# A change to a kernel

A Trainium2 kernel in raw Bass. Each change is traced through the code before it is run; then its result is given, and at the end why.

## The inputs

From the reference program:

~~~python
kernel_name = 'mk_seq_preln_d2_jaxref_r8_9fd5c4'
~~~

The reference program's inputs, by name, type and shape:

~~~text
L0_attn_hidden_states: float32 [1, 1024, 256]
L0_attn_w_qkv: float32 [256, 8192]
L0_attn_w_z: float32 [256, 4096]
L0_attn_w_b: float32 [256, 32]
L0_attn_w_a: float32 [256, 32]
L0_attn_conv_w: float32 [8192, 4]
L0_attn_dt_bias: float32 [32]
L0_attn_A_log: float32 [32]
L0_attn_norm_gamma: float32 [128]
L0_attn_w_out: float32 [4096, 256]
L0_ffn_W1: float32 [512, 256]
L0_ffn_b1: float32 [512]
L0_ffn_W2: float32 [512, 512]
L0_ffn_b2: float32 [512]
L0_ffn_W3: float32 [256, 512]
L0_ffn_b3: float32 [256]
L1_attn_Wq: float32 [256, 256]
L1_attn_bq: float32 [256]
L1_attn_Wk: float32 [256, 256]
L1_attn_bk: float32 [256]
L1_attn_Wv: float32 [256, 256]
L1_attn_bv: float32 [256]
L1_attn_Wo: float32 [256, 256]
L1_attn_bo: float32 [256]
L1_ffn_w_norm: float32 [256]
L1_ffn_w_router: float32 [256, 32]
L1_ffn_w_gate: float32 [32, 256, 176]
L1_ffn_w_up: float32 [32, 256, 176]
L1_ffn_w_down: float32 [32, 176, 256]
L1_ffn_sw_gate: float32 [256, 704]
L1_ffn_sw_up: float32 [256, 704]
L1_ffn_sw_down: float32 [704, 256]
L1_ffn_w_shared_gate: float32 [256, 1]
~~~

## The kernel

This version passes the check below. Parts that the changes do not touch are left out, as marked.

~~~python
from contextlib import ExitStack
import concourse.bass as bass
from concourse import mybir
ALU = mybir.AluOpType
ACT = mybir.ActivationFunctionType
AX_X = mybir.AxisListType.X
F32 = mybir.dt.float32
U32 = mybir.dt.uint32
P = 128
T = 1024
D = 256
KD = D // P
# ... lines 13 to 15 left out
class Alloc:
    psum_banks = None
    def __init__(self, nc, stack, stage, outer=None):
        self.nc, self.stack, self.stage, self.outer = nc, stack, stage, outer
        self.next_bank = 0
        self.sems = []
    def sb(self, name, shape, dtype=F32):
        return self.stack.enter_context(self.nc.sbuf_tensor(f"{self.stage}_{name}", shape, dtype))
    def psum(self, shape):
        first = self.next_bank
        self.next_bank += -(-int(shape[1] * (shape[2] if len(shape) > 2 else 1)) // 512)
        ap = self.psum_banks[:, first:self.next_bank].rearrange("p a b -> p (a b)")
        return ap.rearrange("p (a b) -> p a b", b=shape[2]) if len(shape) > 2 else ap
    def sem(self, name, stage=None):
        stage = stage or self.stage
        if self.outer:
            return self.outer.sem(name, stage)
        self.sems.append(self.stack.enter_context(self.nc.semaphore(f"{stage}_{name}")))
        return self.sems[-1]
    def clear_sems(self):
        with self.nc.Block() as block:
            @block.gpsimd
            def _(pool):
                for s in self.sems:
                    pool.sem_clear(s)
def bc_mid(ap, n):
    p, m = ap.shape
    return ap.unsqueeze(1).to_broadcast([p, n, m])
def bc_last(ap, n):
    p, m = ap.shape
    return ap.unsqueeze(2).to_broadcast([p, m, n])
def layernorm_transposed(nc, a, x, hT, ident, eps, prefetch=None, rms_weight=None, weight_ready=None, xn=None):
# ... lines 48 to 61 left out
    with nc.Block() as block:
# ... lines 63 to 67 left out
        def _(dve):
# ... lines 69 to 94 left out
            for u in range(4):
                dve.wait_ge(s_flip, u + 1)
                kd, half = u // 2, u % 2
                out = hT[:, kd, half * 512:(half + 1) * 512]
                src = flip[u][:].rearrange("p a b -> p (a b)")
                dve.tensor_copy(out, src).then_inc(s_ht, 1)
# ... lines 101 to 111 left out
        def _(pe):
            for u in range(4):
                kd, half = u // 2, u % 2
# ... lines 115 to 119 left out
HK = 16
HD = 2
C = NT
IT = C * HD
# ... lines 124 to 126 left out
G_, NGAM, GAM, TAIL, GAMC, BETA = range(6)
NQ = 6
STEPS = range(HK + 2)
INVERT = range(0, HK)
# ... lines 131 to 133 left out
class Uses:
    def __init__(self, sem, names, steps, before=0):
        self.sem, self.names = sem, names if callable(names) else (lambda h: names)
# ... lines 137 to 141 left out
    def base(self, h):
        return self.start[h]
    def done(self, h, name):
        return self.start[h] + list(self.names(h)).index(name) + 1
    def end(self, h):
        return self.start[h + 1]
    def ahead(self, h, name):
        return self.done(h, name) - 1
QUANTA = [(c, part) for c in range(C) for part in range(3) if (c, part) != (0, 0)]
NQUANTA = len(QUANTA)
PLAN = [
    [("z0", 0)],
    [("p0", None)],
    [("k0", 1), ("p1", None)],
# ... lines 156 to 164 stand in the diff
    [("p5", None), ("flip0", 0)],
    [("norm_k", 1), ("u6a", 3), ("u6b", 0)],
    [("attn0", 1), ("flip1", 2), ("y7_0", 0)],
    [("z3", 1)],
# ... lines 169 to 176 left out
BANK = {name: b for row in PLAN for name, b in row}
# ... lines 178 to 193 left out
def gated_delta(nc, x, hT, consts, d):
    with ExitStack() as stack:
        a = Alloc(nc, stack, "gdn")
        with ExitStack() as inner:
            layernorm_transposed(nc, Alloc(nc, inner, "norm1", a), x, hT, consts["ident"], EPS_LN)
        coef = a.sb("coef", [P, NQ, HK, IT])
        conv_w = a.sb("conv_w", [P, HK, 4, 4])
        gamma = a.sb("gamma", [P, 1])
        powers = a.sb("powers", [P, 2 * C])
# ... lines 203 to 211 stand in the diff
        a = Alloc(nc, stack, "gate", outer)
        w_ba = a.sb("w_ba", [P, KD, 64])
        dt_b = a.sb("dt_b", [P, 32])
        a_log = a.sb("a_log", [P, 32])
# ... lines 216 to 222 left out
        sp = a.sb("sp", [P, C, 32])
        g = a.sb("g", [P, C, 32])
        tot = a.sb("tot", [P, HK * IT])
        diff = a.sb("diff", [P, HK * IT])
        acc = a.psum([P, C, 64])
        cum = a.psum([P, 512])
        total = a.psum([P, 512])
# ... lines 230 to 235 stand in the diff
        s_in = [a.sem(f"in{i}") for i in range(5)]
        s_mm, s_v, s_a, s_cum = a.sem("mm"), a.sem("vector_step"), a.sem("scalar_step"), a.sem("cum")
        def by_head(ap):
            return ap.rearrange("p c (h e) -> p h c e", e=HD)
        def q(k):
            return coef[:, k].rearrange("p h i -> p (h i)")
        def q4(k):
            return coef[:, k].rearrange("p h (c e) -> p h c e", e=HD)
        with nc.Block() as block:
            @block.sync
            def _(sp_):
                sp_.dma_start(w_ba[:], d["w_ba"]).then_inc(s_in[0], 16)
                sp_.dma_start(dt_b[:], d["dt_bias"].to_broadcast([P, 32])).then_inc(s_in[1], 16)
                sp_.dma_start(a_log[:], d["A_log"].to_broadcast([P, 32])).then_inc(s_in[2], 16)
                sp_.dma_start(conv_w[:], d["conv_w"]).then_inc(s_in[3], 16)
                sp_.dma_start(gamma[:], d["gamma"]).then_inc(s_in[4], 16)
                sp_.wait_ge(s_bt, 1)
                sp_.dma_start(beta_dram.rearrange("(half p) t -> p half t", p=P), beta_t[:]).then_inc(s_bstore, 16)
                sp_.wait_ge(s_bstore, 16)
                by_block = beta_dram.rearrange("(h e c) (b i) -> e (c b) h i", e=HD, c=C, i=BLK)
                for e in range(HD):
# ... lines 257 to 265 stand in the diff
                pool.memset(powers[:, C:2 * C], -0.5)
                pool.memset(minus_half[:], -0.5)
            @block.tensor
            def _(pe):
                pe.wait_ge(s_in[0], 16)
                for c in range(C):
                    for kd in range(KD):
                        ins = pe.matmul(acc[:, c], hT[:, kd, c * P:(c + 1) * P], w_ba[:, kd],
# ... lines 274 to 276 left out
                rows = beta_by_e[:].rearrange("p h e c -> p (h e c)")
                for half in range(2):
                    ins = pe.transpose(turned[:, half], rows[:, half * P:(half + 1) * P], consts["ident"][:])
                ins.then_inc(s_turned, 1)
# ... lines 281 to 286 stand in the diff
                act.activation(neg_rate[:], a_log[:], ACT.Exp).then_inc(s_a, 1)
                act.wait_ge(s_v, 2)
                act.activation(e_b[:], ba[:, :, 0:32], ACT.Exp, scale=-1.0).then_inc(s_a, 1)
                act.wait_ge(s_v, 4)
                act.activation(l1[:], ay[:], ACT.Exp, scale=-1.0).then_inc(s_a, 1)
                act.wait_ge(s_v, 7)
                act.activation(ay[:], l1[:], ACT.Ln).then_inc(s_a, 1)
                act.wait_ge(s_v, 11)
                act.wait_ge(s_cum, 2)
                act.activation(q(GAM), diff[:], ACT.Exp).then_inc(s_a, 1)
                act.activation(q(GAMC), tot[:], ACT.Exp).then_inc(s_a, 1)
                act.wait_ge(s_v, 13)
                act.activation(q(TAIL), tot[:], ACT.Exp).then_inc(s_a, 1)
            @block.vector
            def _(dve):
                dve.memset(ones[:], 1.0).then_inc(s_v, 1)
                dve.wait_ge(s_mm, 1)
                dve.tensor_copy(ba[:], acc[:]).then_inc(s_v, 1)
                dve.wait_ge(s_in[1], 16)
                dve.wait_ge(s_v, 2)
                dve.tensor_tensor(y[:], ba[:, :, 32:64], bc_mid(dt_b[:], C), ALU.add).then_inc(s_v, 1)
                dve.wait_ge(s_v, 3)
                dve.scalar_tensor_tensor(ay[:], y[:], -1.0, y[:], ALU.mult, ALU.max).then_inc(s_v, 1)
                dve.wait_ge(s_a, 2)
                dve.tensor_scalar(e_b[:], e_b[:], 1.0, None, ALU.add).then_inc(s_v, 1)
                dve.wait_ge(s_v, 5)
                dve.reciprocal(q4(BETA), by_head(e_b[:])).then_inc(s_v, 1)
                dve.wait_ge(s_v, 6)
                dve.tensor_copy(beta_by_e[:], q4(BETA).rearrange("p h c e -> p h e c")).then_inc(s_beta, 1)
                dve.wait_ge(s_a, 3)
                dve.tensor_scalar(l1[:], l1[:], 1.0, None, ALU.add).then_inc(s_v, 1)
                dve.wait_ge(s_a, 4)
                dve.scalar_tensor_tensor(sp[:], y[:], 0.0, ay[:], ALU.max, ALU.add).then_inc(s_v, 1)
                dve.wait_ge(s_v, 8)
                dve.scalar_tensor_tensor(g[:], sp[:], -1.0, bc_mid(neg_rate[:], C), ALU.mult, ALU.mult).then_inc(s_v, 1)
                dve.wait_ge(s_v, 9)
                dve.tensor_copy(q4(G_), by_head(g[:])).then_inc(s_v, 1)
                dve.wait_ge(s_turned, 1)
                dve.tensor_copy(beta_t[:], turned[:, 0:2]).then_inc(s_bt, 1)
# ... lines 326 to 338 stand in the diff
    y = [a.sb(f"y{j}", [P, T]) for j in range(4)]
    kT = [a.sb(f"kT{i}", [P, T]) for i in range(3)]
    qT = [a.sb(f"qT{i}", [P, T]) for i in range(2)]
    k_tok = [a.sb(f"k_tok{i}", [P, C, P]) for i in range(2)]
    v_s = [a.sb(f"v_s{i}", [P, IT, P]) for i in range(2)]
    k_norm, q_norm = a.sb("k_norm", [P, C]), a.sb("q_norm", [P, C])
    k_root = a.sb("k_root", [P, C])
# ... lines 346 to 352 stand in the diff
    XT = a.sb("XT", [P, BLK // 2, BLK])
    tmp = a.sb("tmp", [P, BLK // 2, BLK])
    own_row = a.sb("own_row", [P, BLK // 2, BLK])
    nd = a.sb("nd", [P, BLK])
    rnd = a.sb("rnd", [P, BLK])
    cb = a.sb("cb", [P, BLK])
    Xh = a.sb("Xh", [P, IT, HALF])
    Y6, Y7 = tmp, Xh
    Uf = [a.sb(f"Uf{i}", [P, IT, P]) for i in range(2)]
    At = [a.sb(f"At{i}", [P, IT, P]) for i in range(2)]
    kd = nc.dram_tensor("kk_blocks", (C, NB, BLK, BLK), F32, kind="Internal").ap()
# ... lines 364 to 377 left out
    bank = [a.psum([P, 4, P]) for i in range(4)]
# ... lines 379 to 383 left out
    def per_head(sem, *names, before=0, steps=INVERT):
        return Uses(a.sem(sem), names, steps, before)
    full = [Uses(a.sem(f"bank{b}_full"), lambda h, b=b: bank_plan(h, b), STEPS) for b in range(4)]
    free = [Uses(a.sem(f"bank{b}_free"), lambda h, b=b: bank_plan(h, b), STEPS) for b in range(4)]
# ... lines 388 to 392 left out
    og_ready = per_head("og_ready", *[f"og{c}" for c in range(C)], steps=SCAN)
    sq_ready = per_head("squares_summed", *[f"sq{c}{e}" for c in range(C) for e in range(HD)], steps=SCAN)
    pair_full = per_head("pair_full", "0", "1", "2", "3", before=4, steps=AHEAD)
    pair_base = per_head("pair_base_written", "0", "1", "2", "3", before=4, steps=AHEAD)
    conv_done = per_head("conv_tap_done", *[f"{j}{t}" for j in range(4) for t in range(3)], before=12, steps=AHEAD)
    w_in_ready = per_head("w_in_loaded", "w", before=1, steps=AHEAD)
    w_z_ready = per_head("w_z_loaded", "w", steps=SCAN)
    w_o_ready = per_head("w_o_loaded", "w", steps=FINISH)
    k_ready = per_head("keys_ready", "k", "sk", before=2, steps=AHEAD)
# ... lines 402 to 408 stand in the diff
    cb_step = per_head("block_scale_step", "nd", "rnd", "cb")
    solve_step = per_head("solve_step", "scale", "init", *[f"{o}{j}" for j in range(BLK - 1) for o in "ma"])
    xd_stored = per_head("inverse_blocks_stored", "0", "1")
    u_loaded = per_head("inverse_blocks_loaded", "0", "1", "2", "3")
    xh_ready = per_head("inverse_blocks_turned", "0", "1", "2")
    x10_ready = per_head("x10_written", "it")
    uf_ready = per_head("inverse_decayed", "0", "1")
    tail_dve = Uses(a.sem("tail_vector"), ["rqs", "rq2", "var0", "var", "fac", "ogn0", "ogn1", "ogn2", "ogn3"], FINISH)
    tail_pow = per_head("tail_pow", "it", steps=FINISH)
    s_const, s_own = a.sem("constants_ready"), a.sem("own_row_loaded")
    s_first_kk, s_first_kneg, s_first_norm, s_first_sum = (a.sem(n) for n in ("first_kk", "first_kneg", "first_norm", "first_norm_read"))
    def flat(ap):
        return ap.rearrange("p a b -> p (a b)")
    def wait(eng, use, value, times=1):
        if value > 0:
            eng.wait_ge(use.sem, value * times)
    with nc.Block() as block:
        @block.sync
        def _(sp):
            def weights(name, use, h, tile):
                sp.dma_start(tile[:], d[name][h]).then_inc(use.sem, 16)
            def key_blocks(h):
                wait(sp, blk_loaded, blk_loaded.base(h), 16)
                for b in range(NB):
                    r = slice(BLK * b, BLK * (b + 1))
                    sp.dma_start(kd[:, b].rearrange("c i j -> i c j"), kneg[h % 2][r, :, r]).then_inc(kd_stored.sem, 16)
                wait(sp, xd_stored, xd_stored.base(h), 16)
                sp.wait_ge(kd_stored.sem, kd_stored.end(h) * 16)
# ... lines 437 to 442 stand in the diff
            weights("w_in", w_in_ready, 1, w_in)
            sp.wait_ge(s_first_kneg, 2)
# ... lines 445 to 450 stand in the diff
                    wait(sp, a_full, a_full.base(h))
                    sp.wait_ge(solve_step.sem, solve_step.end(h))
                    wait(sp, u_loaded, u_loaded.base(h), 16)
                    for s in range(2):
                        sp.dma_start(xd[:, :, :, s].rearrange("k b n i -> (k b) n i"), XT[64 * s:64 * s + 64]).then_inc(xd_stored.sem, 16)
                    sp.wait_ge(xd_stored.sem, xd_stored.end(h) * 16)
                    for b in range(NB):
                        r = slice(BLK * b, BLK * (b + 1))
                        sp.dma_start(Uf[h % 2][r, :, r], xd[:, b].rearrange("k n s i -> (n s) k i")).then_inc(u_loaded.sem, 16)
                if h in AHEAD:
                    for name in ("kk0", "kk1"):
                        sp.wait_ge(free[BANK[name]].sem, free[BANK[name]].done(h, name))
                    key_blocks(h + 1)
                if h in SCAN and h < HK:
# ... lines 465 to 470 stand in the diff
                    sp.wait_ge(full[BANK["out3"]].sem, full[BANK["out3"]].done(h, "out3"))
                    weights("w_o", w_o_ready, h - 1, w_o)
        @block.tensor
        def _(pe):
            def project(u, out):
                j, half = u // 2, u % 2
                for kd_ in range(KD):
                    ins = pe.matmul(out[:, half * 512:(half + 1) * 512], w_in[:, kd_, j * P:(j + 1) * P],
                                    hT[:, kd_, half * 512:(half + 1) * 512], start=kd_ == 0, stop=kd_ == KD - 1)
# ... lines 480 to 490 left out
            def scan_quantum(h, c, part):
                old, cs = (h - 1) % 2, slice(c * P, (c + 1) * P)
                if part == 0:
                    pe.wait_ge(a_free.sem, a_free.ahead(h, f"ks{c}"))
                    pe.matmul(flat(bank_a[:, 0:2]), kT[(h - 1) % 3][:, cs], flat(S[:]), start=True, stop=True).then_inc(a_full.sem, 1)
                    pe.wait_ge(b_free.sem, b_free.ahead(h, f"qs{c}"))
                    pe.matmul(flat(bank_b[:, 0:2]), qT[old][:, cs], flat(S[:]), start=True, stop=True).then_inc(b_full.sem, 1)
                elif part == 1:
                    if c % 4 == 0:
                        pe.wait_ge(uf_ready.sem, uf_ready.base(h) - 1 + c // 4)
                    wait(pe, a_free, a_free.ahead(h, f"tx{c}"))
# ... lines 502 to 505 left out
                else:
                    pe.wait_ge(a_free.sem, a_free.done(h, f"tx{c}"))
                    wait(pe, b_free, b_free.ahead(h, f"o{c}"))
# ... lines 509 to 511 left out
                    if c < C - 1:
                        pe.wait_ge(dt_ready.sem, dt_ready.done(h, f"dt{c}"))
                        pe.matmul(flat(bank_a[:, 0:2]), k_tok[old][:, c], flat(Dt[:]), start=True, stop=True).then_inc(a_full.sem, 1)
            def product(h, name):
                u = int(name[-1]) if name[-1].isdigit() else 0
                par = h % 2
                if name.startswith("p"):
                    if u == 0:
                        pe.wait_ge(w_in_ready.sem, w_in_ready.done(h, "w") * 16)
                    if u % 2 == 0:
                        pe.wait_ge(conv_done.sem, conv_done.ahead(h, f"{u // 2}0"))
# ... lines 523 to 527 left out
                elif name == "k0":
                    pe.wait_ge(k_ready.sem, k_ready.base(h) - 1)
                elif name == "kk0":
                    pe.wait_ge(k_ready.sem, k_ready.done(h, "k"))
                elif name == "norm_k":
                    pe.wait_ge(k_ready.sem, k_ready.done(h, "sk"))
                elif name == "norm_q":
# ... lines 535 to 542 stand in the diff
                    pe.wait_ge(w_o_ready.sem, w_o_ready.done(h, "w") * 16)
                    for k in range(4):
                        pe.wait_ge(free[BANK[f"flip{k}"]].sem, free[BANK[f"flip{k}"]].done(h, f"flip{k}"))
                elif name == "y6a":
                    pe.wait_ge(xh_ready.sem, xh_ready.end(h))
                    pe.wait_ge(free[BANK["y6b"]].sem, free[BANK["y6b"]].ahead(h, "y6b"))
                elif name == "u6a":
                    pe.wait_ge(free[BANK["u6b"]].sem, free[BANK["u6b"]].ahead(h, "u6b"))
                elif name == "y7_0":
# ... lines 552 to 558 stand in the diff
                        c = 2 * u + j
                        for k in range(KD):
                            ins = pe.matmul(flat(bank[b][:, 2 * j:2 * j + 2]), hT[:, k, c * P:(c + 1) * P], w_z[:, k],
                                            start=k == 0, stop=k == KD - 1)
# ... lines 563 to 570 stand in the diff
                    for j in range(4):
                        ins = pe.transpose(bank[b][:, j], kT[h % 3][:, (4 * u + j) * P:(4 * u + j + 1) * P], ident[:])
                    ins.then_inc(full[b].sem, 1)
                elif name.startswith("v"):
                    for j in range(4):
                        c, e = 2 * u + j // 2, j % 2
                        ins = pe.transpose(bank[b][:, j], y[2 + e][:, c * P:(c + 1) * P], ident[:])
                    ins.then_inc(full[b].sem, 1)
                elif name.startswith("flip"):
                    for i in range(4):
                        ins = pe.transpose(bank[b][:, i], og[par][:, 4 * u + i], ident[:])
                    ins.then_inc(full[b].sem, 1)
                elif name.startswith("out"):
# ... lines 584 to 588 left out
                    ins.then_inc(full[b].sem, 1)
                elif name.startswith("attn"):
# ... lines 591 to 593 left out
                    ins.then_inc(full[b].sem, 1)
                elif name == "y6a":
# ... lines 596 to 600 left out
                    ia.then_inc(full[ba].sem, 1)
                    ib.then_inc(full[bb].sem, 1)
                elif name == "u6a":
# ... lines 604 to 610 left out
                    ib.then_inc(full[bb].sem, 1)
                    ia.then_inc(full[ba].sem, 1)
                elif name.startswith("y7"):
# ... lines 614 to 616 left out
                    ins.then_inc(full[b].sem, 1)
                elif name.startswith("u7"):
# ... lines 619 to 623 left out
                    ins.then_inc(full[b].sem, 1)
# ... lines 625 to 644 left out
        def _(act):
            def conv_base(j, head, out, fulls):
                act.wait_ge(pair_full.sem, fulls)
                act.activation(y[j][:], out, ACT.Copy, scale=conv_w[:, head, j, 3:4]).then_inc(pair_base.sem, 1)
# ... lines 649 to 651 left out
            def key_squares(h, before):
                act.wait_ge(k_ready.sem, before)
# ... lines 654 to 670 left out
            def squares(h, c):
# ... lines 672 to 674 left out
                for e in range(HD):
                    wait(act, sq_ready, sq_ready.ahead(h, f"sq{c}{e}"))
                    act.activation(junk[:], og[(h - 1) % 2][:, c * HD + e], ACT.Square,
                                   accum_out=ms[:, c * HD + e:c * HD + e + 1]).then_inc(sq_ready.sem, 1)
# ... lines 679 to 684 stand in the diff
                        if j == 1:
                            act.wait_ge(full[BANK["norm_q"]].sem, full[BANK["norm_q"]].done(h, "norm_q"))
                        elif j >= 2:
# ... lines 688 to 694 stand in the diff
                    if u == 0:
                        wait(act, og_ready, og_ready.base(h))
# ... lines 697 to 706 stand in the diff
                    act.activation(flat(Y6[32:64]), flat(bank[b][:])[32:64], ACT.Copy).then_inc(free[b].sem, 1)
                elif name == "y6b":
                    act.activation(flat(Y6[96:128]), flat(bank[b][:])[96:128], ACT.Copy).then_inc(free[b].sem, 1)
                elif name == "u6a":
                    mine = flat(bank[b][:]).rearrange("p (i n) -> p i n", n=BLK)
                    act.activation(Xh[32:64, :, 0:32], mine[32:64], ACT.Copy).then_inc(x10_ready.sem, 1)
                    act.activation(Uf[par][0:32, :, 32:64], mine[0:32], ACT.Copy).then_inc(free[b].sem, 1)
                elif name == "u6b":
                    mine = flat(bank[b][:]).rearrange("p (i n) -> p i n", n=BLK)
                    act.activation(Uf[par][64:96, :, 96:128], mine[64:96], ACT.Copy).then_inc(free[b].sem, 1)
                elif name.startswith("y7"):
                    act.activation(flat(Y7[64:128, 8 * u:8 * u + 8]), flat(bank[b][:])[64:128], ACT.Copy).then_inc(free[b].sem, 1)
                elif name.startswith("u7"):
                    mine = flat(bank[b][:]).rearrange("p (e c n) -> p e c n", e=HD, n=HALF)
                    dst = Uf[par][:].rearrange("p (e c) i -> p e c i", e=HD)
                    act.activation(dst[0:64, :, 4 * u:4 * u + 4, 64:128], mine[0:64], ACT.Copy).then_inc(free[b].sem, 1)
            def activations(h, k):
                if h in INVERT:
                    conv = conv_done.base(h)
                    if k == 0:
                        act.wait_ge(conv_done.sem, conv - 6)
                        wait(act, b_full, b_full.base(h))
# ... lines 729 to 735 left out
                if h in AHEAD:
                    if k == AT["keys"]:
                        wait(act, a_full, a_full.base(h))
# ... lines 739 to 745 left out
            for u in range(2):
                act.wait_ge(s_first_kk, u + 1)
                act.activation(flat(kneg[0][:, 4 * u:4 * u + 4]), pair[:, 512 * u:512 * u + 512], ACT.Copy, scale=-1.0).then_inc(s_first_kneg, 1)
# ... lines 749 to 758 left out
        def _(dve):
# ... lines 760 to 767 left out
            def scan_quantum(h, c, part):
# ... lines 769 to 778 left out
                else:
# ... lines 780 to 794 left out
                    if c == 0:
                        for k in range(4):
                            b = BANK[f"flip{k}"]
                            if h - 1 in FINISH:
                                dve.wait_ge(full[b].sem, full[b].done(h - 1, f"flip{k}"))
                        dve.tensor_copy(mine, bank_b[:, 0:2]).then_inc(b_free.sem, 1)
                    else:
                        dve.tensor_tensor(mine, bank_b[:, 0:2], O1[:], ALU.add).then_inc(b_free.sem, 1)
                    dve.wait_ge(b_free.sem, b_free.done(h, f"o{c}"))
                    dve.tensor_tensor(mine, mine, gate, ALU.mult).then_inc(og_ready.sem, 1)
            def block_scales(h):
                dve.wait_ge(blk_loaded.sem, blk_loaded.end(h) * 16)
                wait(dve, solve_step, solve_step.base(h))
                diag = flat(A0[:])[:, 0:BLK * BLK:BLK + 1]
                dve.tensor_scalar(nd[:], diag, -1.0, EPS, ALU.mult, ALU.add).then_inc(cb_step.sem, 1)
# ... lines 810 to 812 left out
                dve.tensor_tensor(cb[:], rnd[:], beta_rows[:, h], ALU.mult).then_inc(cb_step.sem, 1)
            def turn_blocks(h):
                dve.wait_ge(u_loaded.sem, u_loaded.end(h) * 16)
# ... lines 816 to 819 left out
            def decay_inverse(h, u):
                b = BANK[f"u7_{u}"]
                dve.wait_ge(free[b].sem, free[b].done(h, f"u7_{u}"))
                part = Uf[h % 2][:].rearrange("p (e c) i -> p e c i", e=HD)[:, :, 4 * u:4 * u + 4]
                mine = Dm[:].rearrange("p (c e) i -> p e c i", e=HD)[:, :, 4 * u:4 * u + 4]
                dve.tensor_tensor(part, part, mine, ALU.mult).then_inc(uf_ready.sem, 1)
            def norm_factors(h):
                dve.wait_ge(tail_pow.sem, tail_pow.done(h, "it"))
                dve.tensor_tensor(fac[:].rearrange("p (c e) -> p c e", e=HD), rs[:].rearrange("p (c e) -> p c e", e=HD),
                                  bc_last(rqs[:], HD), ALU.mult).then_inc(tail_dve.sem, 1)
            def normalize(h, u):
# ... lines 831 to 833 left out
                dve.tensor_tensor(mine, mine, bc_last(fac[:, 4 * u:4 * u + 4], P), ALU.mult).then_inc(tail_dve.sem, 1)
            def evacuate(h, name):
                par, b = h % 2, BANK[name]
                u = int(name[-1]) if name[-1].isdigit() else 0
                if name in ("k0", "k1"):
                    dve.wait_ge(full[b].sem, full[b].done(h, name))
                    dve.tensor_copy(flat(k_tok[par][:, 4 * u:4 * u + 4]), flat(bank[b][:])).then_inc(free[b].sem, 1)
                elif name == "norm_k":
                    dve.wait_ge(full[b].sem, full[b].done(h, name))
                    dve.wait_ge(k_root_ready.sem, k_root_ready.base(h))
                    dve.tensor_scalar(k_norm[:], bank[b][:, 0, 0:C], EPS, None, ALU.add).then_inc(free[b].sem, 1)
                elif name == "norm_q":
                    dve.wait_ge(full[b].sem, full[b].done(h, name))
                    wait(dve, q_root_ready, q_root_ready.base(h))
                    dve.tensor_scalar(q_norm[:], bank[b][:, 0, 0:C], EPS, None, ALU.add).then_inc(free[b].sem, 1)
                elif name.startswith("v"):
                    if u == 0:
                        dve.wait_ge(k_root_ready.sem, k_root_ready.base(h))
                    dve.wait_ge(full[b].sem, full[b].done(h, name))
                    dve.tensor_tensor(v_s[par][:, 4 * u:4 * u + 4].rearrange("p (c e) i -> p c (e i)", e=HD),
                                      bank[b][:].rearrange("p (c e) i -> p c (e i)", e=HD),
                                      bc_last(k_root[:, 2 * u:2 * u + 2], HD * P), ALU.mult).then_inc(free[b].sem, 1)
                elif name.startswith("out"):
# ... lines 857 to 862 stand in the diff
                    for j in range(4):
                        it = 2 * (4 * u + j)
                        ins = dve.tensor_tensor(At[par][:, it:it + 2], bc_mid(bank[b][:, j], 2), Dm[:, it:it + 2], ALU.mult)
                    ins.then_inc(free[b].sem, 1)
            def variance(h):
                dve.wait_ge(q_root_ready.sem, q_root_ready.done(h - 2, "it"))
                dve.tensor_scalar(rqs[:], q_root[h % 2][:], float(P) ** -0.5, None, ALU.mult).then_inc(tail_dve.sem, 1)
                dve.wait_ge(tail_dve.sem, tail_dve.done(h, "rqs"))
                dve.tensor_tensor(rq2[:], rqs[:], rqs[:], ALU.mult).then_inc(tail_dve.sem, 1)
                dve.wait_ge(tail_dve.sem, tail_dve.done(h, "rq2"))
                dve.wait_ge(sq_ready.sem, sq_ready.end(h - 1))
                dve.tensor_tensor(var[:].rearrange("p (c e) -> p c e", e=HD), ms[:].rearrange("p (c e) -> p c e", e=HD),
                                  bc_last(rq2[:], HD), ALU.mult).then_inc(tail_dve.sem, 1)
                dve.wait_ge(tail_dve.sem, tail_dve.done(h, "var0"))
                dve.tensor_scalar(var[:], var[:], 1.0 / P, EPS, ALU.mult, ALU.add).then_inc(tail_dve.sem, 1)
# ... lines 878 to 881 left out
            for j in range(4):
                for t in range(3):
                    conv_tap(j, t, 0, first_pairs[j], j + 1, 3 * j + t)
                if j == 1:
# ... lines 886 to 891 stand in the diff
                        scan_quantum(h, *QUANTA[k])
                    if h in FINISH:
                        if k == AT["variance"]:
                            variance(h)
# ... lines 896 to 899 left out
                    if k == AT["turn"] and h in INVERT:
# ... lines 901 to 905 left out
                    if h in AHEAD:
                        for j, t in TAPS.get(k, ()):
                            conv_tap(j, t, h + 1, pair, pair_base.done(h, str(j)), conv_done.ahead(h, f"{j}{t}"))
                    if k in INVERSE and h in INVERT:
                        decay_inverse(h, INVERSE.index(k))
            for u in range(4):
                b = BANK[f"out{u}"]
# ... lines 913 to 929 stand in the diff
                pool.wait_ge(cb_step.sem, cb_step.done(h, "cb"))
                pool.tensor_tensor(A0[:], A0[:], bc_mid(cb[:], BLK), ALU.mult).then_inc(solve_step.sem, 1)
                wait(pool, xd_stored, xd_stored.base(h), 16)
                pool.tensor_tensor(XT[:], own_row[:], bc_mid(cb[:], BLK // 2), ALU.mult).then_inc(solve_step.sem, 1)
                for j in range(BLK - 1):
                    n, m = j // 2 + 1, BLK - 1 - j
                    pool.wait_ge(solve_step.sem, solve_step.ahead(h, f"m{j}"))
                    pool.tensor_tensor(tmp[:, 0:n, 0:m], bc_last(XT[:, 0:n, j], m), bc_mid(A0[:, j, j + 1:BLK], n),
# ... lines 938 to 946 stand in the diff
            for h in STEPS:
                if h in INVERT:
                    b = BANK["norm_q"]
                    pool.wait_ge(free[b].sem, free[b].done(h, "norm_q"))
                    pool.tensor_tensor(q_root[h % 2][:], q_norm[:], powers[:, C:2 * C], ALU.pow).then_inc(q_root_ready.sem, 1)
# ... lines 952 to 963 stand in the diff
                    b = BANK["u6a"]
                    pool.wait_ge(full[b].sem, full[b].done(h, "u6a"))
                    eliminate(h + 1)
F1 = 512
NF = F1 // P
def perceptron(nc, x, hT, consts, d, load_experts):
    with ExitStack() as stack:
        a = Alloc(nc, stack, "mlp")
# ... lines 972 to 978 left out
        loaded = {n: a.sem(f"{n}_loaded") for n in names}
        def prefetch(sp):
            for n in names:
                src = d[f"mlp_{n}"]
                sp.dma_start(tiles[n][:], src.to_broadcast([P, D]) if n == "b3" else src).then_inc(loaded[n], 16)
# ... lines 984 to 987 left out
        bank = [a.psum([P, 512]) for i in range(4)]
# ... lines 989 to 991 left out
        with nc.Block() as block:
            @block.tensor
            def _(pe):
                pe.wait_ge(loaded["w1"], 16)
                for n, (l, half, f) in enumerate(units):
# ... lines 997 to 1000 left out
                    if l == 1 and f == 0:
                        pe.wait_ge(s_relu, NF * (half + 1))
                    src, w, nk = (hT, w1, KD) if l == 0 else (h[0], w2, NF)
# ... lines 1004 to 1035 left out
NH = 4
DH = D // NH
def attention(nc, x, hT, consts, d):
    ident = consts["ident"]
    with ExitStack() as stack:
# ... lines 1041 to 1046 left out
        def prefetch(sp):
            for n in names:
                src = d[f"attn_{n}"]
# ... lines 1050 to 1065 left out
        bank = [score[0][:, 0:512], score[1][:, 0:512], flip[0][:].rearrange("p a b -> p (a b)"), mix[:]]
        s_full, s_qk, s_v = a.sem("proj_ready"), a.sem("qk_written"), a.sem("v_written")
# ... lines 1068 to 1103 left out
        rows = [(hh, t) for hh in range(NH) for t in range(NT)]
# ... lines 1105 to 1189 left out
        with nc.Block() as block:
            @block.tensor
            def _(pe):
                for u in range(4):
                    f, half = u // 2, u % 2
# ... lines 1195 to 1208 left out
            def _(act):
                for u in range(4):
                    f, half = u // 2, u % 2
# ... lines 1212 to 1225 left out
TOPK = 4
# ... lines 1227 to 1232 left out
def mixture(nc, x, hT, consts, d, w_gu, gu_loaded, buf, ybuf, s_zeroed, out):
    ident = consts["ident"]
    with ExitStack() as stack:
# ... lines 1236 to 1240 left out
        rows = a.sb("rows", [P, NT * TOPK], U32)
# ... lines 1242 to 1249 left out
        def prefetch(sp):
            for n in names:
                src = d[f"moe_{n}"]
# ... lines 1253 to 1263 left out
def route_and_share(nc, a, x, hT, consts, xn, w_r, iota, loaded, sw_gu, sw_down, rows, wv, buf, s_zeroed):
    N = NT * TOPK
    before_, ones = consts["before"], a.sb("ones", [P, P])
# ... lines 1267 to 1290 left out
    s_lg, s_ones, s_r, s_e = a.sem("logits_ready"), a.sem("ones_ready"), a.sem("routing_step"), a.sem("exp_step")
# ... lines 1292 to 1295 left out
    with nc.Block() as block:
# ... lines 1297 to 1349 left out
        def _(dve):
            def hidden(n):
                half, f = units[n]
# ... lines 1353 to 1424 left out
def experts(nc, a, consts, d, w_gu, gu_loaded, buf, ybuf):
    ident = consts["ident"]
    be = [a.sb(f"be{i}", [P, D]) for i in range(UN)]
# ... lines 1428 to 1590 left out
def combine(nc, a, x, rows, wv, ybuf, out):
# ... lines 1592 to 1595 left out
    with nc.Block() as block:
        @block.gpsimd
        def _(pool):
            for n in range(NT * TOPK):
                if n >= NB:
                    pool.wait_ge(s_sum, n - NB + 1)
                pool.indirect_dma_start(out=yg[n % NB][:], out_offset=None, in_=ybuf,
                                        in_offset=bass.IndirectOffsetOnAxis(ap=rows[:, n:n + 1], axis=0)).then_inc(s_g[n % NB], 16)
        @block.vector
        def _(dve):
            for n in range(NT * TOPK):
# ... lines 1607 to 1610 left out
                dve.scalar_tensor_tensor(x[:, t], yg[n % NB][:], wv[:, n:n + 1], x[:, t], ALU.mult, ALU.add).then_inc(s_sum, 1)
        @block.sync
        def _(sp):
            o = out.rearrange("a (t p) n -> p (a t) n", p=P)
            for t in range(NT):
# ... lines 1616 to 1627 stand in the diff
    zeros = a.sb("zeros", [P, D])
    s_const = [a.sem(f"const_{n}_loaded") for n in CONSTS]
    with nc.Block() as block:
        @block.sync
        def _(sp):
            sp.dma_start(x[:], d["x"].rearrange("(t p) n -> p t n", p=P)).then_inc(s_x, 16)
            for n, s in zip(CONSTS, s_const):
                sp.dma_start(consts[n][:], d[n]).then_inc(s, 16)
# ... lines 1636 to 1645 left out
def program(nc, d, out, stages=4):
    with ExitStack() as stack:
        a = Alloc(nc, stack, "main")
        Alloc.psum_banks = stack.enter_context(nc.psum_tensor("psum_banks", [P, 8, 512], F32))
        x = a.sb("x", [P, NT, D])
        hT = a.sb("hT", [P, KD, T])
        buf = nc.dram_tensor("expert_rows", (E * CAP, D), F32, kind="Internal").ap()
        ybuf = nc.dram_tensor("expert_out", (E * CAP, D), F32, kind="Internal").ap()
        s_zeroed = a.sem("expert_rows_zeroed")
        consts = load_constants(nc, a, d, x, buf, s_zeroed)
        gated_delta(nc, x, hT, consts, d)
        w_gu = a.sb("w_gu", [P, E, KD, 2 * FE])
        gu_loaded = [a.sem(f"w_gu{i}_loaded") for i in range(4)]
# ... lines 1659 to 1674 left out
                sp.wait_ge(s_out, 16)
def shape_constants():
    import numpy as np
    j, i = np.indices((P, P))
# ... lines 1679 to 1685 stand in the diff
    def rows(w):
        w = np.asarray(w)
        return w.reshape(w.shape[0] // P, P, -1).transpose(1, 0, 2)
    out = {"x": np.asarray(inp["L0_attn_hidden_states"]).reshape(T, D)}
    w = rows(inp["L0_attn_w_qkv"])
    q, k, v = w[..., :2048], w[..., 2048:4096], w[..., 4096:]
    q, k = (m.reshape(P, KD, HK, P) for m in (q, k))
    v = v.reshape(P, KD, HK, 2 * P)
    out["w_in"] = np.concatenate([k, q, v], -1).transpose(2, 0, 1, 3)
# ... lines 1695 to 1734 left out
~~~

## The check

Each version is built for the chip and then run in the instruction-level simulator with its race detector on. The run must end, and the outputs must be finite and agree with the reference within bounds. A version can fail by a data race, a semaphore race, a deadlock, NaN or inf, wrong values, a read of memory that it has not written, or a refusal by the build. The simulator fills memory that was never written with NaN and refuses most reads of bytes that still belong to an earlier tile. The race detector takes semaphore waits and drains, with what follows from them, as order. Queue order serves between TensorE's matmuls and transposes, except in the row-tile case below; on another engine it does not order a compute instruction's write after an earlier compute instruction's read, whatever the distance. It also counts as data races, when nothing orders them, two engines on one PSUM bank and 32-partition quadrant, reads included; two matmuls from different row tiles of one tiling mode into one bank and quadrant; and two Pool instructions in which different Q7 cores both read or both write the same 16 partitions, the cores being counted from each operand's start partition. A wait on an engine's compute instruction covers its earlier compute instructions. Most reads of SBUF or PSUM bytes last written under another tensor's name are refused, padding included.

## Change 1, to the kernel above

~~~diff
--- before.py
+++ after.py
@@ -156,9 +156,9 @@
     [("k1", 2), ("z1", 3)],
     [("norm_q", 0)],
     [("v0", 1), ("v1", 2), ("v2", 3)],
-    [("p2", None), ("decay0", 1)],
-    [("p3", None), ("decay1", 2), ("decay2", 0)],
-    [("decay3", 0)],
+    [("p2", None)],
+    [("p3", None)],
+    [("decay0", 0), ("decay1", 1), ("decay2", 2), ("decay3", 3)],
     [("kk0", 1), ("kk1", 3), ("v3", 0)],
     [("y6a", 3), ("y6b", 0), ("z2", 1)],
     [("p4", None)],
@@ -203,9 +203,9 @@
         minus_half = a.sb("minus_half", [P, IT])
         beta_rows = a.sb("beta_rows", [P, HK, BLK])
         S = a.sb("S", [P, HD, P])
-        gate_coefficients(nc, a, hT, consts, d, coef, conv_w, gamma, powers, minus_half, beta_rows)
+        cum_rows = gate_coefficients(nc, a, hT, consts, d, coef, conv_w, gamma, powers, minus_half, beta_rows)
         with ExitStack() as inner:
-            heads(nc, Alloc(nc, inner, "heads", a), x, hT, consts, d, coef, conv_w, gamma, powers, minus_half, S, beta_rows)
+            heads(nc, Alloc(nc, inner, "heads", a), x, hT, consts, d, coef, conv_w, gamma, powers, minus_half, S, beta_rows, cum_rows)
         a.clear_sems()
 def gate_coefficients(nc, outer, hT, consts, d, coef, conv_w, gamma, powers, minus_half, beta_rows):
     with ExitStack() as stack:
@@ -230,6 +230,9 @@
         turned = a.psum([P, 4, P])
         beta_by_e = a.sb("beta_by_e", [P, HK, HD, C])
         beta_t = a.sb("beta_t", [P, 2, P])
+        cum_t = a.sb("cum_t", [P, 2, 2, P])
+        cum_dram = nc.dram_tensor("cum_dram", (2, HK * IT, P), F32, kind="Internal").ap()
+        s_cturned, s_ct, s_cstore = a.sem("cum_turned"), a.sem("cum_turned_copied"), a.sem("cum_stored")
         beta_dram = nc.dram_tensor("beta_dram", (HK * HD * C, P), F32, kind="Internal").ap()
         s_beta, s_turned, s_bt = a.sem("beta_regrouped"), a.sem("beta_turned"), a.sem("beta_turned_copied")
         s_bstore, s_bload = a.sem("beta_stored"), a.sem("beta_rows_loaded")
@@ -257,9 +260,13 @@
                     for s in range(2):
                         p0 = 64 * s + 32 * e
                         sp_.dma_start(beta_rows[p0:p0 + 32], by_block[e]).then_inc(s_bload, 16)
+                sp_.wait_ge(s_ct, 2)
+                for sign in range(2):
+                    sp_.dma_start(cum_dram[sign].rearrange("(half p) t -> p half t", p=P), cum_t[:, sign]).then_inc(s_cstore, 16)
                 sp_.wait_ge(s_in[3], 16)
                 sp_.wait_ge(s_in[4], 16)
                 sp_.wait_ge(s_bload, 64)
+                sp_.wait_ge(s_cstore, 32)
             @block.gpsimd
             def _(pool):
                 pool.memset(powers[:, 0:C], 0.5)
@@ -281,6 +288,10 @@
                 pe.wait_ge(s_v, 10)
                 pe.matmul(cum[:, 0:HK * IT], consts["upto"][:], q(G_), start=True, stop=True).then_inc(s_cum, 1)
                 pe.matmul(total[:, 0:HK * IT], ones[:], q(G_), start=True, stop=True).then_inc(s_cum, 1)
+                pe.wait_ge(s_v, 11)
+                for half in range(2):
+                    ins = pe.transpose(turned[:, 2 + half], diff[:, half * P:(half + 1) * P], consts["ident"][:])
+                ins.then_inc(s_cturned, 1)
             @block.scalar
             def _(act):
                 act.wait_ge(s_in[2], 16)
@@ -326,13 +337,17 @@
                 dve.wait_ge(s_cum, 2)
                 dve.tensor_copy(tot[:], total[:, 0:HK * IT])
                 dve.tensor_copy(diff[:], cum[:, 0:HK * IT]).then_inc(s_v, 1)
+                dve.wait_ge(s_cturned, 1)
+                dve.tensor_copy(cum_t[:, 0], turned[:, 2:4]).then_inc(s_ct, 1)
+                dve.tensor_scalar(cum_t[:, 1], turned[:, 2:4], -1.0, None, ALU.mult).then_inc(s_ct, 1)
                 dve.wait_ge(s_a, 6)
                 dve.tensor_scalar(q(NGAM), q(GAM), -1.0, None, ALU.mult).then_inc(s_v, 1)
                 dve.wait_ge(s_v, 11)
                 dve.tensor_tensor(tot[:], tot[:], diff[:], ALU.subtract).then_inc(s_v, 1)
                 dve.wait_ge(s_a, 7)
-def heads(nc, a, x, hT, consts, d, coef, conv_w, gamma, powers, minus_half, S, beta_rows):
-    ident, upto, after = consts["ident"], consts["upto"], consts["after"]
+        return cum_dram
+def heads(nc, a, x, hT, consts, d, coef, conv_w, gamma, powers, minus_half, S, beta_rows, cum_rows):
+    ident, upto = consts["ident"], consts["upto"]
     w_in = a.sb("w_in", [P, KD, 4 * P])
     w_z = a.sb("w_z", [P, KD, HD * P])
     w_o = a.sb("w_o", [P, HD, D])
@@ -346,7 +361,9 @@
     q_root = [a.sb(f"q_root{i}", [P, C]) for i in range(2)]
     ones_col = a.sb("ones_col", [P, 1])
     z = a.sb("z", [P, C, HD * P])
-    gU = [a.sb(f"gU{g}", [P, 4, P]) for g in range(4)]
+    row_from = [a.sb(f"row_from{i}", [P, 4, P]) for i in range(2)]
+    row_to = [a.sb(f"row_to{i}", [P, 4, P]) for i in range(2)]
+    limit = a.sb("limit", [P, P])
     Dm = a.sb("Dm", [P, IT, P])
     kneg = [a.sb(f"kneg{i}", [P, C, P]) for i in range(2)]
     A0 = a.sb("A0", [P, BLK, BLK])
@@ -402,7 +419,8 @@
     act_ready = per_head("silu_ready", "q", "sq", "v0", "v1")
     k_root_ready = per_head("key_root_ready", "it", before=1, steps=AHEAD)
     q_root_ready = per_head("query_root_ready", "it")
-    gu_ready = per_head("g_columns_ready", "0", "1", "2", "3")
+    s_rows = [a.sem(f"gate_rows{i}_loaded") for i in range(2)]
+    s_ones, s_limit = a.sem("rows_of_ones"), a.sem("limit_written")
     dm_ready = per_head("decay_masked", "0", "1", "2", "3")
     kd_stored = per_head("kk_blocks_stored", "0", "1", "2", "3")
     blk_loaded = per_head("kk_blocks_loaded", "0", "1", "2", "3")
@@ -437,6 +455,10 @@
                 for g in range(4):
                     sp.dma_start(A0[32 * g:32 * g + 32].rearrange("p i j -> p (i j)"),
                                  kd.rearrange("c b i j -> (c b) (i j)")).then_inc(blk_loaded.sem, 16)
+            def gate_rows(h):
+                for sign, rows in enumerate([row_to, row_from]):
+                    src = cum_rows[sign, IT * h:IT * (h + 1)].rearrange("(g s) t -> g s t", g=4)
+                    sp.dma_start(rows[h % 2][sign:P:32], src).then_inc(s_rows[h % 2], 16)
             sp.dma_start(w_in[:], d["w_in"][0]).then_inc(w_in_ready.sem, 16)
             sp.dma_start(own_row[:], d["own_row"]).then_inc(s_own, 16)
             sp.wait_ge(pair_full.sem, 4)
@@ -445,6 +467,9 @@
             key_blocks(0)
             weights("w_z", w_z_ready, 0, w_z)
             weights("w_o", w_o_ready, 0, w_o)
+            sp.wait_ge(s_ones, 4)
+            gate_rows(0)
+            gate_rows(1)
             sp.wait_ge(s_const, 1)
             for h in STEPS:
                 if h in INVERT:
@@ -465,6 +490,8 @@
                     sp.wait_ge(full[BANK["z3"]].sem, full[BANK["z3"]].done(h, "z3"))
                     weights("w_z", w_z_ready, h, w_z)
                 if h + 2 < HK:
+                    sp.wait_ge(full[BANK["decay3"]].sem, full[BANK["decay3"]].done(h, "decay3"))
+                    gate_rows(h + 2)
                     sp.wait_ge(pair_full.sem, pair_full.done(h, "3"))
                     weights("w_in", w_in_ready, h + 2, w_in)
                 if h in FINISH and h <= HK:
@@ -535,8 +562,11 @@
                     pe.wait_ge(act_ready.sem, act_ready.done(h, "sq"))
                 elif name == "v0":
                     pe.wait_ge(act_ready.sem, act_ready.done(h, "v1"))
-                elif name.startswith("decay"):
-                    pe.wait_ge(gu_ready.sem, gu_ready.done(h, str(u)))
+                elif name == "decay0":
+                    pe.wait_ge(s_rows[par], 32 * (h // 2 + 1))
+                    for g in range(1, 4):
+                        more = free[BANK[f"decay{g}"]]
+                        wait(pe, more, more.ahead(h, f"decay{g}"))
                 elif name.startswith("flip"):
                     pe.wait_ge(tail_dve.sem, tail_dve.done(h, f"ogn{u}"))
                 elif name == "out0":
@@ -552,7 +582,7 @@
                     pe.wait_ge(x10_ready.sem, x10_ready.done(h, "it"))
                 elif name == "u7_0":
                     pe.wait_ge(free[BANK["u6b"]].sem, free[BANK["u6b"]].done(h, "u6b"))
-                if name not in ("y6b", "u6b"):
+                if name not in ("y6b", "u6b", "decay1", "decay2", "decay3"):
                     wait(pe, free[b], free[b].ahead(h, name))
                 if name.startswith("z"):
                     for j in range(2):
@@ -563,8 +593,13 @@
                     ins.then_inc(full[b].sem, 1)
                 elif name.startswith("kk"):
                     key_products(bank[b], u, kT[(h + 1) % 3]).then_inc(full[b].sem, 1)
-                elif name.startswith("decay"):
-                    pe.matmul(flat(bank[b][:]), after[:], flat(gU[u][:]), start=True, stop=True).then_inc(full[b].sem, 1)
+                elif name == "decay0":
+                    for s in range(4):
+                        for g in range(4):
+                            r, out = slice(32 * g, 32 * g + 2), bank[BANK[f"decay{g}"]]
+                            ins = pe.matmul(out[:, s], row_from[par][r, s], row_to[par][r, s], start=True, stop=True)
+                            if s == 3:
+                                ins.then_inc(full[BANK[f"decay{g}"]].sem, 1)
                 elif name.startswith("norm"):
                     norms(bank[b][:, 0], y[int(name == "norm_q")]).then_inc(full[b].sem, 1)
                 elif name.startswith("k"):
@@ -679,6 +714,11 @@
             def evacuate(h, name):
                 par, b = h % 2, BANK[name]
                 u = int(name[-1]) if name[-1].isdigit() else 0
+                if name.startswith("decay"):
+                    act.wait_ge(free[b].sem, free[b].done(h, name))
+                    part = flat(Dm[:, 4 * u:4 * u + 4])
+                    act.activation(part, part, ACT.Exp).then_inc(dm_ready.sem, 1)
+                    return
                 if name.startswith("p"):
                     if u % 2:
                         j = u // 2
@@ -688,7 +728,7 @@
                             act.wait_ge(full[BANK["v3"]].sem, full[BANK["v3"]].done(h, "v3"))
                         conv_base(j, h + 1, pair[:], pair_full.done(h, str(j)))
                     return
-                if not (name[0] in "zuy" or name[:2] in ("kk", "fl", "de")):
+                if not (name[0] in "zuy" or name[:2] in ("kk", "fl")):
                     return
                 act.wait_ge(full[b].sem, full[b].done(h, name))
                 if name.startswith("z"):
@@ -697,10 +737,6 @@
                     act.activation(z[:, 2 * u:2 * u + 2].rearrange("p a b -> p (a b)"), flat(bank[b][:]), ACT.Silu).then_inc(free[b].sem, 1)
                 elif name.startswith("kk"):
                     act.activation(flat(kneg[1 - par][:, 4 * u:4 * u + 4]), flat(bank[b][:]), ACT.Copy, scale=-1.0).then_inc(free[b].sem, 1)
-                elif name.startswith("decay"):
-                    if u == 0:
-                        wait(act, uf_ready, uf_ready.base(h))
-                    act.activation(flat(Dm[:, 4 * u:4 * u + 4]), flat(bank[b][:]), ACT.Exp).then_inc(free[b].sem, 1)
                 elif name.startswith("flip"):
                     act.activation(flat(ogT[:, 4 * u:4 * u + 4]), flat(bank[b][:]), ACT.Copy, scale=gamma[:]).then_inc(free[b].sem, 1)
                 elif name == "y6a":
@@ -857,6 +893,9 @@
                     dve.wait_ge(full[b].sem, full[b].done(h, name))
                     xs = flat(x[:, 2 * u:2 * u + 2])
                     dve.tensor_tensor(xs, xs, flat(bank[b][:]), ALU.add).then_inc(free[b].sem, 1)
+                elif name.startswith("decay"):
+                    dve.wait_ge(full[b].sem, full[b].done(h, name))
+                    dve.tensor_tensor(Dm[:, 4 * u:4 * u + 4], bank[b][:], bc_mid(limit[:], 4), ALU.min).then_inc(free[b].sem, 1)
                 elif name.startswith("attn"):
                     dve.wait_ge(full[b].sem, full[b].done(h, name))
                     dve.wait_ge(dm_ready.sem, dm_ready.done(h, str(2 * u + 1)))
@@ -886,6 +925,7 @@
                     dve.wait_ge(s_first_norm, 1)
                     dve.tensor_scalar(k_norm[:], pair[:, 0:C], EPS, None, ALU.add).then_inc(s_first_sum, 1)
             block_scales(0)
+            dve.wait_ge(s_limit, 1)
             for h in STEPS:
                 for k in range(NQUANTA):
                     if h in SCAN:
@@ -913,17 +953,6 @@
                 dve.wait_ge(free[b].sem, free[b].done(HK + 1, f"out{u}"))
         @block.gpsimd
         def _(pool):
-            def columns_of_g(h, g):
-                if h:
-                    b = BANK[f"decay{g}"]
-                    pool.wait_ge(full[b].sem, full[b].done(h - 1, f"decay{g}"))
-                src = coef[:, G_, h, 4 * g:4 * g + 4]
-                pool.tensor_tensor(gU[g][:], bc_mid(upto[:], 4), bc_last(src, P), ALU.mult).then_inc(gu_ready.sem, 1)
-            def mask_decay(h, g):
-                b = BANK[f"decay{g}"]
-                pool.wait_ge(free[b].sem, free[b].done(h, f"decay{g}"))
-                part = Dm[:, 4 * g:4 * g + 4]
-                pool.tensor_tensor(part, part, bc_mid(upto[:], 4), ALU.mult).then_inc(dm_ready.sem, 1)
             def key_root():
                 pool.tensor_tensor(k_root[:], k_norm[:], powers[:, 0:C], ALU.pow).then_inc(k_root_ready.sem, 1)
             def eliminate(h):
@@ -938,9 +967,11 @@
                                        ALU.mult).then_inc(solve_step.sem, 1)
                     pool.wait_ge(solve_step.sem, solve_step.done(h, f"m{j}"))
                     pool.tensor_tensor(XT[:, 0:n, j + 1:BLK], XT[:, 0:n, j + 1:BLK], tmp[:, 0:n, 0:m], ALU.add).then_inc(solve_step.sem, 1)
+            for i in range(2):
+                pool.memset(row_from[i][:], 1.0).then_inc(s_ones, 1)
+                pool.memset(row_to[i][:], 1.0).then_inc(s_ones, 1)
+            pool.tensor_scalar(limit[:], upto[:], 1e30, -1e30, ALU.mult, ALU.add).then_inc(s_limit, 1)
             pool.wait_ge(s_own, 16)
-            for g in range(4):
-                columns_of_g(0, g)
             pool.wait_ge(s_first_sum, 1)
             key_root()
             eliminate(0)
@@ -952,12 +983,7 @@
                 if h in FINISH:
                     pool.wait_ge(tail_dve.sem, tail_dve.done(h, "var"))
                     pool.tensor_tensor(rs[:], var[:], minus_half[:], ALU.pow).then_inc(tail_pow.sem, 1)
-                if h in INVERT:
-                    for g in range(4):
-                        mask_decay(h, g)
                 if h in AHEAD:
-                    for g in range(4):
-                        columns_of_g(h + 1, g)
                     b = BANK["norm_k"]
                     pool.wait_ge(free[b].sem, free[b].done(h, "norm_k"))
                     key_root()
@@ -1616,12 +1642,11 @@
                 sp.wait_ge(s_sum, TOPK * (t + 1))
                 sp.dma_start(o[:, t], x[:, t]).then_inc(s_out, 16)
             sp.wait_ge(s_out, 16 * NT)
-CONSTS = ["ident", "upto", "after", "before"]
+CONSTS = ["ident", "upto", "before"]
 def load_constants(nc, a, d, x, buf, s_zeroed):
     consts = {
         "ident": a.sb("ident", [P, P]),
         "upto": a.sb("upto", [P, P]),
-        "after": a.sb("after", [P, P]),
         "before": a.sb("before", [P, P]),
     }
     s_x, s_zero = a.sem("x_loaded"), a.sem("zero_row_ready")
@@ -1679,7 +1704,7 @@
     p, n, r = np.indices((P, BLK // 2, BLK))
     own = r == 2 * n + p // HALF
     f = np.float32
-    return {"ident": np.eye(P, dtype=f), "upto": (j <= i).astype(f), "after": (j > i).astype(f), "before": (j < i).astype(f),
+    return {"ident": np.eye(P, dtype=f), "upto": (j <= i).astype(f), "before": (j < i).astype(f),
             "own_row": own.astype(f)}
 def layouts(inp):
     import numpy as np
~~~

### Trace

1. The diff in order.
   - PLAN: the four decays move to one row, banks 0, 1, 2, 3.
   - `gated_delta`: passes `cum_rows`.
   - Gate: `cum_t`, `cum_dram`, three semaphores, two stores, two transposes into `turned[:, 2:4]`, two DVE copies.
   - `heads`: `gU` goes; `row_from`, `row_to`, `limit`, `s_rows`, `s_ones`, `s_limit` come.
   - sync: `gate_rows`.
   - tensor: 16 two-row matmuls under `decay0`.
   - scalar: Exp in place on `Dm`. vector: min out of PSUM.
   - gpsimd: memsets and `limit`; `columns_of_g` and `mask_decay` go.
   - Constants: `after` goes.

2. Gate block, `s_v`. The vector increments are ones 1, ba 2, y 3, ay 4, e_b 5, BETA 6, l1 7, sp 8, g 9, G_ 10, diff 11. PE waits for 11 and transposes `diff`, which is therefore written. DVE waits for `s_cturned` only after it has issued the diff copy, so there is no cycle. Afterwards NGAM gives 12 and tot gives 13, as ACT expects. `s_a` still reaches 6 on GAMC before `tot` is overwritten.

3. Does the new transpose collide with DVE in the `turned` bank? `dve.tensor_copy(beta_t[:], turned[:, 0:2])` stands before the diff copy in the DVE queue. A wait on `s_v` 11 covers it. The two cum_t readers come after `s_cturned`. No open pair remains in that bank.

4. Stores. `s_ct` 2 means both signs are written. Two DMAs of 16 each meet `wait_ge(s_cstore, 32)`, the full sum, so `cum_t` is not released early and `cum_dram` has landed. Row half*128+p holds column h*16+i of `diff`, and `cum_rows[sign, IT*h:IT*(h+1)]` picks head h. Index 4g+s matches `Dm[:, 4u:4u+4]`.

5. Row contents. `rows[h % 2][sign:P:32]` names partitions 0,32,64,96 of `row_to` (cum) and 1,33,65,97 of `row_from` (-cum). The DMA steps partitions in its leading dimension only; the Trainium skill's DMA page warns about later dimensions. Source and destination are both 4x4x128. All other bytes were memset to 1 under the same names, and sync waits for `s_ones` 4, the sum of four memsets, before any load.

6. Values. `lhsT.T @ rhs` gives out[m,n] = 1*cum[n] + (-cum[m])*1. The old product summed g over m<k<=n, the same number where m<=n. Limit is 1e30-1e30 = 0 where upto is 1, and -1e30 elsewhere. The min keeps nonpositive differences and sends the rest to -1e30, whose Exp is 0, which replaces the mask. On the diagonal cum-cum is 0, so Exp is 1. Positive overflow before Exp is cut off by the min. Cancellation in fp32 costs some low bits of the difference only.

7. Row tiles. Group g starts at partition 32g with K=2 and writes only `BANK["decay{g}"]` = g. For s=0 the banks are 0,1,2,3; the same for s=3. No two row tiles share a bank. Each matmul is its own group in separate columns, so clearing the written-bits loses nothing. M=128 and N=128 fit.

8. Bank reuse. `decay0` waits for free[1], free[2], free[3] at `ahead`, and the general line waits for free[0]. Earlier users are norm_q in 0 and v0, v1, v2 in 1, 2, 3, all freed by DVE in rows 4 and 5. Decay1 to decay3 match no printed product branch. Each full is incremented once, at s=3. Then kk0 (1), kk1 (3), v3 (0) wait for free at `ahead`, now incremented by the DVE min. ACT no longer reads these banks for decay.

9. `s_rows` counts. h=0 waits 32 on index 0, h=1 waits 32 on index 1, h=2 waits 64, h=15 waits 256. `gate_rows(h + 2)` follows `full[decay3].done(h)`, which lies after PE's wait for head h, so no early increment can fill a count. Does it overwrite rows still being read? The increment is on the last matmul, g=3 s=3; the skill's TensorE page has matmuls complete in program order, and the wait covers the other 15. The last load, h=13, fetches head 15.

10. `Dm` write after read. The removed `wait(act, uf_ready, ...)` guarded it. DVE now writes `Dm` at row 8 of step h, while `decay_inverse(h-1, 1)` on DVE read its 8 to 15. DVE queue order does not suffice. PE's own uf_ready wait of 2h comes only at quantum (4,1), k=12, after row 8 (quantum (3,0)). What else orders it? PE's decay waits on free from v0, v1, v2 of step h, which are DVE instructions later than decay_inverse(h-1) and attn(h-1). DVE then waits on the full of those matmuls. The chain DVE, PE, DVE closes it.

11. ACT on `Dm`. ACT waits for `free[b].done(h, name)`, so Exp follows the min. `dm_ready` rises 1..4 per head in order. attn0 waits for "1" and attn1 for "3", covering its 0..7 and 8..15. `decay_inverse` waits for u7's free, an ACT instruction after the Exps. Next step's min follows DVE's attn wait on the last Exp. The uf_ready order ACT lost is implied by its wait on a later DVE instruction.

12. Pool removals. The kept instructions retain their own waits: q_root on norm_q's free, rs on var, key_root on norm_k's free, which lies after v3's read of `k_root` in the DVE queue, and eliminate on full u6a. `limit` reads upto and is awaited by `s_limit` before the loop. The operands are SBUF, so Pool may run it.

13. Cycle at startup or in row 8? Pool's memsets wait for nothing. Sync passes key_blocks(0), then `s_ones`. In a step sync already waits for kk0 and kk1, later than decay3, so the new wait adds nothing behind it. PE row 8 needs DVE rows 4 and 5; DVE row 8 needs PE; ACT needs DVE. No loop shows. The lines dispatching rows on each engine are left out.

14. Space. Heads lose 8192 bytes of gU and gain 8192 of rows plus 512 of limit; `after` frees 512. Gate grows by 2048. No printed line still uses `after`.

15. The riskiest access is the DVE min writing `Dm` over bytes its own queue read in the previous step. PE's waits on free for v0, v1 and v2, then `dve.wait_ge(full[b].sem, full[b].done(h, name))`, close it. No fault was found, so the forecast is a pass.

Verdict before the run: it passes the check (chance of passing: 85 in 100).

### Result

The version passed the check. It also gave the right result on a Trainium2 chip.

## Why change 1 passed

A near version failed with a semaphore race:

~~~text
SemaphoreRace: PE (I-902) waits for semaphore $158 heads_gate_rows_loaded >= 32, which can be met by SP (I-326) (incremented it to 16), SP (I-327) (incremented it to 32) and also by SP (I-328) (incremented it to 48), SP (I-329) (incremented it to 64): on hardware the wait may pass after either.
~~~

From that version to this one:

~~~diff
--- before.py
+++ after.py
@@ -420,5 +420,5 @@
     k_root_ready = per_head("key_root_ready", "it", before=1, steps=AHEAD)
     q_root_ready = per_head("query_root_ready", "it")
-    rows_loaded = per_head("gate_rows_loaded", "to", "from")
+    s_rows = [a.sem(f"gate_rows{i}_loaded") for i in range(2)]
     s_ones, s_limit = a.sem("rows_of_ones"), a.sem("limit_written")
     dm_ready = per_head("decay_masked", "0", "1", "2", "3")
@@ -459,5 +459,5 @@
                 for sign, rows in enumerate([row_to, row_from]):
                     src = cum_rows[sign, IT * h:IT * (h + 1)].rearrange("(g s) t -> g s t", g=4)
-                    sp.dma_start(rows[h % 2][sign:P:32], src).then_inc(rows_loaded.sem, 16)
+                    sp.dma_start(rows[h % 2][sign:P:32], src).then_inc(s_rows[h % 2], 16)
             sp.dma_start(w_in[:], d["w_in"][0]).then_inc(w_in_ready.sem, 16)
             sp.dma_start(own_row[:], d["own_row"]).then_inc(s_own, 16)
@@ -564,5 +564,5 @@
                     pe.wait_ge(act_ready.sem, act_ready.done(h, "v1"))
                 elif name == "decay0":
-                    pe.wait_ge(rows_loaded.sem, rows_loaded.end(h) * 16)
+                    pe.wait_ge(s_rows[par], 32 * (h // 2 + 1))
                     for g in range(1, 4):
                         more = free[BANK[f"decay{g}"]]
~~~

The place most easily broken is the prefetch of gate rows. Sync issues `gate_rows(0)` and `gate_rows(1)` back to back, each two DMAs of 16, and nothing makes PE read head 0's rows between them.

In the near version all four DMAs raised one semaphore. PE waited for 32, while SP I-326 to I-329 could bring it to 64. The message says the wait can be met by either pair. Likely I-326 and I-327 are head 0's loads and I-328 and I-329 head 1's. The Trainium skill's DMA page gives the same rule: engines finish independently, so a later DMA's partial increments can fill an earlier count, and each slot in flight needs its own semaphore.

Here `.then_inc(s_rows[h % 2], 16)` splits the counts by buffer. Head 0's wait, `pe.wait_ge(s_rows[par], 32 * (h // 2 + 1))`, needs 32 on index 0, where only head 0's two DMAs are outstanding. The next to use index 0 is `gate_rows(2)`. Sync issues it after `sp.wait_ge(full[BANK["decay3"]].sem, full[BANK["decay3"]].done(h, "decay3"))` with h=0. That increment comes from the last decay matmul, behind PE's wait for 32, and also shows that the old rows were read. Head 2 then waits for 64.

The trace in hindsight. Step 9 decided it: it counted 32, 32, 64 and 256 on the two semaphores and tied each refill to `full[decay3]`, which follows PE's wait. The near version's message confirms that this was the sensitive place. The pass and the right result on the chip settle, for this version, the open points of steps 6 and 13: the fp32 cancellation in cum[n]-cum[m] stays within the bounds, and the new sync wait closes no cycle, although the lines that dispatch the rows are left out. Step 10's chain from DVE through PE's waits on `free` back to DVE stands without the removed `uf_ready` wait, and the race detector raised nothing there. Step 13 rested partly on those left-out lines.

To carry over. When a change prefetches into two alternating buffers by DMA, check that every wait's count can be met by only one set of loads, and that a buffer's next load is issued only after the reader has passed its wait and finished reading.
